# A change to a kernel

A Trainium2 kernel in raw Bass. Each change is traced through the code before it is run; then its result is given, and at the end why.

## The inputs

From the reference program:

~~~python
kernel_name = 'mk_metaformer_d1_conv_nchw128_r2_fd9990'
~~~

The reference program's inputs, by name, type and shape:

~~~text
x: float32 [16, 64, 36, 100]
L0_conv_w_d: float32 [64, 64, 1, 9]
L0_conv_w_u: float32 [64, 64, 1, 9]
L0_conv_w_r: float32 [64, 64, 9, 1]
L0_conv_w_l: float32 [64, 64, 9, 1]
L0_ffn_router_w: float32 [64, 8]
L0_ffn_router_b: float32 [8]
L0_ffn_expert_w: float32 [8, 64, 64]
L0_ffn_expert_b: float32 [8, 64]
~~~

## The kernel

This version passes the check below.

~~~python
from contextlib import ExitStack
import concourse.bass as bass
from concourse import mybir
F32 = mybir.dt.float32
F32R = mybir.dt.float32r
ALU = mybir.AluOpType
ACT = mybir.ActivationFunctionType
AX = mybir.AxisListType
def metaformer_kernel(nc, x, w_d, w_u, w_r, w_l, router_w, router_b, expert_w, expert_b, out):
    B, C, H, W = x.shape
    TAPS = w_d.shape[-1]
    E = expert_w.shape[0]
    P = 2 * C
    HP, WP = H // 2, W // 2
    SH = TAPS // 2 + 1
    SHIFTS = [0, -1, 1, -2, 2]
    TAPE = TAPS + 1
    G = 2
    BG = B // G
    REG = B * W
    NV, NH = BG * WP, HP * BG
    CH = 4
    BC = B // CH
    NC = REG // CH
    TN = 128
    TILES = -(-REG // TN)
    TAIL = REG - (TILES - 1) * TN
    NG = TILES * 2
    BIG = 1.0e30
    ctx = ExitStack()
    with ctx:
        def sb(name, shape, dt=F32):
            return ctx.enter_context(nc.sbuf_tensor(name, shape, dt))
        def sem(name):
            return ctx.enter_context(nc.semaphore(name))
        act_buf = sb("act_buf", [P, HP * REG])
        rows = act_buf[:, :].rearrange("p (h b w) -> p h b w", h=H, b=B)
        cols = act_buf[:, :].rearrange("p (j b w) -> p j b w", j=HP, b=B)
        x_in = sb("x_in", [P, 2, B, W])
        parts = sb("parts", [P, 2 * 2 * REG], F32R)
        nwv = SH * P
        vw = parts[:, 0:4 * nwv].rearrange("p (k l s m) -> p k l s m", k=2, l=2, s=SH)
        NPAD = BG * (WP + 2)
        carry = parts[:, 4 * nwv:4 * nwv + 2 * G * NPAD].rearrange("p (l g b w) -> p l g b w", l=2, g=G, b=BG)
        tok = parts[:, :].rearrange("p (s l n) -> p s l n", s=2, l=2)
        NSM = NG * E
        scratch = sb("scratch", [P, 2 * E * P + 6 * NSM])
        raw_w = scratch[:, 0:4 * C * TAPS].rearrange("p (k n) -> p k n", k=4)
        tape = act_buf[:, (HP * REG - 4 * C * TAPE):].rearrange("p (k t c) -> p k t c", k=4, t=TAPE)
        new_row = scratch[:, 0:2 * 2 * G * NV].rearrange("p (a q g n) -> p a q g n", a=2, q=2, g=G)
        sm = scratch[:, 2 * E * P:].rearrange("p (k n e) -> p k n e", k=6, e=E)
        logit, hit, first = (sm[:, k] for k in range(3))
        gate = [sm[:, 3], sm[:, 4]]
        logit_row = scratch[:, 2 * E * P:2 * E * P + NSM].rearrange("p (t n) -> p t n", n=2 * E)
        late = sb("late", [P, SH * 2 * P])
        hw = late[:, 0:2 * nwv].rearrange("p (k s m) -> p k s m", k=2, s=SH)
        more = sb("more", [P, E * P])
        x_parts = sb("x_parts", [P, 2, 2, NC], F32R)
        sq_parts = parts[:, 2 * 2 * REG - 2 * 2 * NC:].rearrange("p (b l n) -> p b l n", b=2, l=2)
        gated = [scratch[:, 0:E * P], scratch[:, E * P:2 * E * P], late[:, 0:E * P], more[:, :]]
        gated = [g.rearrange("p (e m) -> p e m", e=E) for g in gated]
        early = act_buf[:, (HP - 8) * REG:(HP - 8) * REG + 3 * 4 * NC].rearrange("p (k b n) -> p k b n", k=3, b=4)
        kbuf = sb("kbuf", [P, G, HP, BG])
        sq = sb("sq", [P, 2, NC])
        lnv = sb("lnv", [P, 2, NC])
        rstd = sb("rstd", [P, 2, NC])
        ident = sb("ident", [P, P])
        mean_w = sb("mean_w", [P, P])
        center_w = sb("center_w", [P, P])
        mean_r = sb("mean_r", [P, P], F32R)
        center_r = sb("center_r", [P, P], F32R)
        eps_c = sb("eps_c", [P, 3])
        rank_w = sb("rank_w", [P, NG, E])
        ew = sb("ew", [P, E * C + E])
        eb = sb("eb", [P, E * C + E])
        em = sb("em", [P, 2, E * C], F32R)
        rm = sb("rm", [P, 2, 2, E], F32R)
        best = sb("best", [P, 3, NG])
        twin = [ctx.enter_context(nc.psum_tensor(f"twin{i}", [P, 2, 512], F32)) for i in range(4)]
        banks = [twin[i // 2][:, i % 2] for i in range(8)]
        CONV = [0, 1]
        CEN, VAR = [2, 3], [4, 5]
        TLN = [4, 5]
        LOG, SUM = 6, 7
        PREP = [6, 7]
        FILL_D, FILL_V = [0, 1, 2, 3], [4, 5, 7, 4]
        ACT_TILES = (2, 4, 5, 6, 7, 8, 9, 10)
        TERMS = [(0, 0), (0, 1), (1, 0)]
        LAG = 2
        SEQ = 2 * TILES
        QUAD = 4
        GROUPS = -(-TILES // QUAD)
        def act_gates(j, p):
            return len(ACT_TILES) * j + sum(a <= p for a in ACT_TILES)
        def stage_of(k):
            k = k % SEQ
            return k % 4 if k < SEQ - 6 else (k - (SEQ - 6)) % 3
        def stage(slot, p):
            return gated[stage_of(TILES * slot + p)]
        def stage_age(slot, p):
            k = TILES * slot + p
            return next(d for d in range(1, SEQ) if stage_of(k - d) == stage_of(k))
        def later(n):
            return not isinstance(n, int) or n > 0
        SMN = 17
        GAP_STEP = 8
        EX_STEP = 12
        STEP_AT = [(7, 0), (7, 1), (7, 2), (8, 0), (8, 1), (8, 2), (9, 0), (9, 1), (9, 2), (10, 0), (10, 1), (10, 2),
                   (11, 0), (11, 1), (11, 2), (12, 0), (12, 1)]
        LOGITS_AT = (4, 5, 5, 6)
        EXP_TILE = STEP_AT[GAP_STEP - 1][0] + 1
        s_wraw_v = sem("s_wraw_v")
        s_wraw_h = sem("s_wraw_h")
        s_eraw = sem("s_eraw")
        s_x = [sem("s_x0"), sem("s_x1")]
        s_id0 = sem("s_id0")
        s_id = sem("s_id")
        s_cst = sem("s_cst")
        s_tape0 = sem("s_tape0")
        s_tape = sem("s_tape")
        s_wt = sem("s_wt")
        s_wh = sem("s_wh")
        s_wv = sem("s_wv")
        s_cmean = sem("s_cmean")
        s_em = sem("s_em")
        s_cr = sem("s_cr")
        s_xp = sem("s_xp")
        s_sqa = sem("s_sqa")
        s_sqb = sem("s_sqb")
        s_d = sem("s_d")
        s_sq = sem("s_sq")
        s_v = sem("s_v")
        s_ln = sem("s_ln")
        s_r = sem("s_r")
        s_xn = sem("s_xn")
        s_h = [sem(f"s_h{g}") for g in range(G)]
        s_l = [sem(f"s_l{g}") for g in range(G)]
        s_mm = [sem(f"s_mm{g}") for g in range(G)]
        s_new = [sem(f"s_new{g}") for g in range(G)]
        s_trv = sem("s_trv")
        s_tra = sem("s_tra")
        s_k = [sem(f"s_k{g}") for g in range(G)]
        s_hm = [sem(f"s_hm{g}") for g in range(G)]
        s_cb = [sem(f"s_cb{g}") for g in range(G)]
        s_t = sem("s_t")
        s_d2 = sem("s_d2")
        s_sq2 = sem("s_sq2")
        s_v2 = sem("s_v2")
        s_ln2 = sem("s_ln2")
        s_r2 = sem("s_r2")
        s_xn2 = sem("s_xn2")
        s_th = sem("s_th")
        s_tl = sem("s_tl")
        s_lt = sem("s_lt")
        s_sm = sem("s_sm")
        s_ex = sem("s_ex")
        s_p = sem("s_p")
        s_g = sem("s_g")
        s_ga = sem("s_ga")
        s_ps = sem("s_ps")
        s_y = sem("s_y")
        s_o = sem("s_o")
        s_out = sem("s_out")
        block = ctx.enter_context(nc.Block())
        def pair_view(dram, j, q):
            return dram.rearrange("b c (j q) w -> q j c b w", q=2)[q, j]
        def load_conv(engine, k, w):
            for q in range(2):
                engine.dma_start(raw_w[q * C:(q + 1) * C, k], w.rearrange("o i a b -> o (i a b)")).then_inc(s_wraw_v if k < 2 else s_wraw_h, 16)
        @block.sync
        def _(sp):
            def load(j, slot):
                for q in range(2):
                    sp.dma_start(x_in[q * C:(q + 1) * C, slot], pair_view(x, j, q)).then_inc(s_x[slot], 16)
            load(0, 0)
            load(1, 1)
            load_conv(sp, 2, w_r)
            load_conv(sp, 3, w_l)
            for q in range(2):
                half = slice(q * C, (q + 1) * C)
                sp.dma_start(ew[half, 0:E * C].rearrange("p (e c) -> p e c", e=E),
                              expert_w.rearrange("e d c -> d e c")).then_inc(s_eraw, 16)
                sp.dma_start(ew[half, E * C:], router_w).then_inc(s_eraw, 16)
            sp.dma_start(eb[:, 0:E * C],
                          expert_b.rearrange("(o e) c -> o (e c)", o=1).broadcast_to([P, E * C])).then_inc(s_eraw, 16)
            sp.dma_start(eb[:, E * C:], router_b.rearrange("(o e) -> o e", o=1).broadcast_to([P, E])).then_inc(s_eraw, 16)
            with sp.Fori(1, HP // 2) as i:
                for slot in range(2):
                    sp.wait_ge(s_d, 2 * CH * i - CH + CH * slot)
                    load(2 * i + slot, slot)
            for slot in range(2):
                sp.wait_ge(s_d, CH * (HP - 1 + slot))
                load(slot, slot)
            def store(j):
                sp.wait_ge(s_o, 2 + GROUPS * (j + 1))
                for q in range(2):
                    sp.dma_start(pair_view(out, j, q), cols[q * C:(q + 1) * C, j]).then_inc(s_out, 16)
            def reload(j, slot):
                sp.wait_ge(s_t, CH * (j - 1))
                load(j, slot)
            reload(2, 0)
            with sp.Fori(0, HP // 2 - 2) as i:
                for slot in range(2):
                    reload(2 * i + slot + 3, 1 - slot)
                    store(2 * i + slot)
            reload(HP - 1, 1)
            for j in range(HP - 4, HP):
                store(j)
            sp.wait_ge(s_out, HP * 32)
        @block.gpsimd
        def _(pool):
            nc.gpsimd.memset(ident[:, :], 0.0).then_inc(s_id0, 1)
            pool.wait_ge(s_id0, 1)
            nc.gpsimd.affine_select(out=ident[:, :], in_=ident[:, :], compare_op=ALU.not_equal, fill=1.0,
                                    base=0, pattern=[[-1, P]], channel_multiplier=1).then_inc(s_id, 1)
            zero = eps_c[:, 2:3]
            def split_x(slot, c, n, b):
                m = n - 2 * CH
                src = x_in[:, slot, c * BC:(c + 1) * BC].rearrange("p b w -> p (b w)")
                pool.wait_ge(s_d, n - 1)
                nc.gpsimd.tensor_tensor(x_parts[:, b, 0], src, zero.to_broadcast([P, NC]), ALU.add).then_inc(s_xp, 1)
                pool.wait_ge(s_xp, 2 * m + 1)
                nc.gpsimd.tensor_tensor(x_parts[:, b, 1], src, x_parts[:, b, 0].bitcast(F32), ALU.subtract).then_inc(s_xp, 1)
            with pool.Fori(1, HP // 2) as i:
                for slot in range(2):
                    pool.wait_ge(s_x[slot], 32 * (i + 1))
                    for c in range(CH):
                        split_x(slot, c, CH * (2 * i + slot) + c, c % 2)
            def residual(j, slot, c):
                t = cols[:, j, c * BC:(c + 1) * BC]
                nc.gpsimd.tensor_tensor(t, t, x_in[:, slot, c * BC:(c + 1) * BC], ALU.add).then_inc(s_t, 1)
            def pair_sums(j, slot, p):
                pool.wait_ge(s_g, TILES * j + p + 1)
                if p in ACT_TILES:
                    pool.wait_ge(s_ga, act_gates(j, p))
                buf = stage(slot, p)
                nc.gpsimd.tensor_tensor(buf[:, 0:4], buf[:, 0:4], buf[:, 4:8], ALU.add).then_inc(s_ps, 1)
            def region(j, slot, ahead, visit):
                for p in range(TILES):
                    if ahead is not None and p in (6, 8, 10, 12):
                        if p == 6:
                            pool.wait_ge(s_x[slot], 32 * (HP // 2 + visit))
                        residual(ahead, slot, p // 2 - 3)
                    if j is not None:
                        pair_sums(j, slot, p)
            for g in range(G):
                pool.wait_ge(s_cb[g], 2 * W - 2)
            region(None, 0, 0, 1)
            region(None, 1, 1, 1)
            region(0, 0, 2, 2)
            with pool.Fori(1, HP // 2 - 1) as i:
                region(2 * i - 1, 1, 2 * i + 1, i + 1)
                region(2 * i, 0, 2 * i + 2, i + 2)
            region(HP - 3, 1, HP - 1, HP // 2)
            region(HP - 2, 0, None, None)
            region(HP - 1, 1, None, None)
        NCST = 4 + E + 3 + 1
        @block.scalar
        def _(act):
            load_conv(act, 0, w_d)
            load_conv(act, 1, w_u)
            nc.scalar.preload_act_table_set("natural_log_exp_and_others")
            def square(n, b):
                act.wait_ge(s_d, n + 1)
                for dst in (sq_parts[:, b, 0], sq[:, b]):
                    act.activation(dst, banks[CEN[b]][:, 0:NC], ACT.Square).then_inc(s_sqa, 1)
            def inv_std(n, b):
                act.wait_ge(s_v, n + 1)
                act.wait_ge(s_xn, n + 1)
                act.activation(lnv[:, b], banks[VAR[b]][:, 0:NC], ACT.Ln, bias=eps_c[:, 0:1]).then_inc(s_ln, 1)
                act.wait_ge(s_ln, n + 1)
                act.activation(rstd[:, b], lnv[:, b], ACT.Exp, scale=-0.5).then_inc(s_r, 1)
            act.wait_ge(s_cst, NCST)
            for k in range(2 * CH + 2):
                if k < 2 * CH:
                    act.wait_ge(s_d, k + 1)
                    act.activation(early[:, 0, k % 4], banks[k % 4][:, 0:NC], ACT.Square).then_inc(s_sq, 1)
                if k >= 2:
                    act.wait_ge(s_v, k - 1)
                    if k >= 6:
                        act.wait_ge(s_xn, k - 3)
                    act.activation(early[:, 1, (k - 2) % 4], banks[4 + (k - 2) % 4][:, 0:NC], ACT.Ln,
                                   bias=eps_c[:, 0:1]).then_inc(s_ln, 1)
                    act.wait_ge(s_ln, k - 1)
                    act.activation(early[:, 2, (k - 2) % 4], early[:, 1, (k - 2) % 4], ACT.Exp,
                                   scale=-0.5).then_inc(s_r, 1)
            for n in range(8):
                k = n // 2
                act.wait_ge(s_wt, n + 1)
                lo, hi = (0, 4) if n % 2 == 0 else (4, SH)
                dst = vw[:, k, 0, lo:hi] if k < 2 else hw[:, k - 2, lo:hi]
                act.activation(dst, banks[n][:, 0:(hi - lo) * P].rearrange("p (s m) -> p s m", m=P),
                               ACT.Copy).then_inc(s_wh, 1)
            act.wait_ge(s_xn, 2 + 2 * CH)
            for g in range(G):
                act.activation(carry[:, 0, g, :, 1:WP + 1],
                               rows[:, 0, g * BG:(g + 1) * BG], ACT.Copy).then_inc(s_h[g], 1)
            def down_round(t, g):
                act.wait_ge(s_new[g], t)
                act.activation(carry[:, 0, g, :, 1:WP + 1],
                               rows[:, t, g * BG:(g + 1) * BG], ACT.Copy).then_inc(s_h[g], 1)
            def down_pair(i, norm):
                for m in range(CH):
                    if norm:
                        square(CH * (i + 2) + m, m % 2)
                    down_round(2 * i + 1 + m // G, m % G)
                    if norm:
                        inv_std(CH * (i + 2) + m, m % 2)
            with act.Fori(0, (HP - 2) // 2) as i:
                for u in range(2):
                    down_pair(2 * i + u, True)
            down_pair(HP - 2, False)
            for g in range(G):
                down_round(H - 1, g)
            def round_row(t, par, q):
                for g in range(G):
                    act.wait_ge(s_new[g], t)
                    act.activation(carry[:, 0, g, :, 1:WP + 1],
                                   new_row[:, par, q, g].rearrange("p (b w) -> p b w", b=BG), ACT.Copy).then_inc(s_h[g], 1)
            def move_cross(j, par):
                for g in range(G):
                    for q in range(2):
                        dst = cols[q * C:(q + 1) * C, j, g * BG:(g + 1) * BG].rearrange("p b (w a) -> p b w a", a=2)[:, :, :, 1 - q]
                        src = new_row[(1 - q) * C:(2 - q) * C, par, q, g].rearrange("p (b w) -> p b w", b=BG)
                        act.activation(dst, src, ACT.Copy).then_inc(s_tra, 1)
            round_row(H, 1, 0)
            act.wait_ge(s_trv, G)
            move_cross(HP - 1, 1)
            with act.Fori(0, (HP - 2) // 2) as i:
                for par in range(2):
                    t = 4 * i + 2 * par + H + 1
                    round_row(t, par, 1)
                    round_row(t + 1, par, 0)
                    move_cross(HP - 2 - par - 2 * i, par)
            round_row(2 * H - 3, 0, 1)
            for g in range(G):
                act.wait_ge(s_new[g], 2 * H - 2)
            move_cross(0, 0)
            def copy_back(u, w):
                for g in range(G):
                    act.wait_ge(s_k[g], u + 1)
                    act.activation(cols[:, :, g * BG:(g + 1) * BG, w], kbuf[:, g], ACT.Copy).then_inc(s_cb[g], 1)
            with act.Fori(1, W) as u:
                copy_back(u, u)
            with act.Fori(W, 2 * W - 2) as u:
                w = u * -1 + (2 * W - 2)
                copy_back(u, w)
            def norm_square(j, c, bank=None):
                act.wait_ge(s_d2, CH * j + c + 1)
                src = banks[TLN[c % 2] if bank is None else bank]
                act.activation(sq[:, c % 2], src[:, 0:NC], ACT.Square).then_inc(s_sq2, 1)
            def norm_std(j, c, bank=None):
                n = CH * j + c
                src = banks[TLN[1 - c % 2] if bank is None else bank]
                act.wait_ge(s_v2, n + 1)
                act.activation(lnv[:, c % 2], src[:, 0:NC], ACT.Ln, bias=eps_c[:, 1:2]).then_inc(s_ln2, 1)
                act.wait_ge(s_ln2, n + 1)
                act.activation(rstd[:, c % 2], lnv[:, c % 2], ACT.Exp, scale=-0.5).then_inc(s_r2, 1)
            def first_part(j, slot, c, bank=None):
                xn = banks[TLN[c % 2] if bank is None else bank]
                act.wait_ge(s_xn2, CH * j + c + 1)
                if c == 0 and later(j - 1):
                    act.wait_ge(s_p, TILES * (j - 1))
                act.activation(tok[:, slot, 0, c * NC:(c + 1) * NC], xn[:, 0:NC], ACT.Identity, bias=1.0).then_inc(s_th, 1)
            def exponential(j):
                act.wait_ge(s_sm, SMN * j + GAP_STEP)
                act.activation(best[:, 1], best[:, 0], ACT.Exp).then_inc(s_ex, 1)
            def gate_odd(j, slot, p):
                n = TILES * j + p
                act.wait_ge(s_sm, SMN * (j + 1))
                if later(n - stage_age(slot, p) + 1):
                    act.wait_ge(s_y, n - stage_age(slot, p) + 1)
                act.wait_ge(s_p, n + 1)
                for e in range(E):
                    last = act.activation(stage(slot, p)[:, e, C:P], twin[(TILES * slot + p) % 2][:, 1, e * C:(e + 1) * C],
                                          ACT.Copy, scale=gate[slot][:, 2 * p + 1, e:e + 1])
                last.then_inc(s_ga, 1)
            def region(j, slot, now, ahead):
                for p in range(TILES):
                    if now is not None and p == EXP_TILE:
                        exponential(now)
                    if now is not None and j is not None:
                        if p in (0, 2, 4):
                            first_part(now, 1 - slot, p // 2 + 1)
                        if p in (0, 2):
                            norm_square(now, p // 2 + 2)
                        if p in (1, 3):
                            norm_std(now, (p + 3) // 2)
                    if ahead is not None:
                        if p == 9:
                            norm_square(ahead, 0)
                        if p == 10:
                            norm_std(ahead, 0)
                        if p == 11:
                            first_part(ahead, slot, 0)
                            norm_square(ahead, 1)
                        if p == 12:
                            norm_std(ahead, 1)
                    if j is not None and p in ACT_TILES:
                        gate_odd(j, slot, p)
            norm_square(0, 0, FILL_D[0])
            for c in range(CH):
                if c < CH - 1:
                    norm_square(0, c + 1, FILL_D[c + 1])
                if c >= 2:
                    act.wait_ge(s_xn2, c - 1)
                norm_std(0, c, FILL_V[c])
                first_part(0, 0, c, FILL_D[c])
            region(None, 1, 0, 1)
            region(0, 0, 1, 2)
            with act.Fori(1, HP // 2 - 1) as i:
                region(2 * i - 1, 1, 2 * i, 2 * i + 1)
                region(2 * i, 0, 2 * i + 1, 2 * i + 2)
            region(HP - 3, 1, HP - 2, HP - 1)
            region(HP - 2, 0, HP - 1, None)
            region(HP - 1, 1, None, None)
        @block.vector
        def _(dve):
            nc.vector.memset(best[:, :, :], 0.0).then_inc(s_xn, 2)
            for edge in (0, WP + 1):
                for k in range(2):
                    nc.vector.memset(carry[:, k, :, :, edge].bitcast(F32), 0.0).then_inc(s_tape0, 1)
            for q in range(2):
                nc.vector.memset(tape[q * C:(q + 1) * C, :, (1 - q) * TAPS], 0.0).then_inc(s_tape0, 1)
            nc.vector.memset(lnv[:, 0, 0:1], 0.0).then_inc(s_o, 2)
            nc.vector.memset(lnv[:, 0, 1:2], 0.0).then_inc(s_tra, 1)
            for g in range(G):
                nc.vector.memset(lnv[:, 1, g:g + 1], 0.0).then_inc(s_cb[g], 1)
            for q in range(2):
                for a in range(2):
                    nc.vector.memset(mean_w[q * C:(q + 1) * C, a * C:(a + 1) * C],
                                     1.0 / C if a == q else 0.0).then_inc(s_cst, 1)
            for e in range(E):
                nc.vector.memset(rank_w[:, :, e], float(E - e)).then_inc(s_cst, 1)
            nc.vector.memset(eps_c[:, 0:1], 1.0e-6).then_inc(s_cst, 1)
            nc.vector.memset(eps_c[:, 1:2], 1.0e-5).then_inc(s_cst, 1)
            nc.vector.memset(eps_c[:, 2:3], 0.0).then_inc(s_cst, 1)
            dve.wait_ge(s_id, 1)
            dve.wait_ge(s_cst, 4)
            nc.vector.tensor_tensor(center_w[:, :], ident[:, :], mean_w[:, :], ALU.subtract).then_inc(s_cst, 1)
            dve.wait_ge(s_wraw_v, 4 * 16)
            dve.wait_ge(s_tape0, 6)
            def space_taps(k):
                for q in range(2):
                    nc.vector.tensor_copy(tape[q * C:(q + 1) * C, k, q:q + TAPS],
                                          raw_w[q * C:(q + 1) * C, k].rearrange("p (c t) -> p t c", t=TAPS)).then_inc(s_tape, 1)
            space_taps(0)
            space_taps(1)
            dve.wait_ge(s_cst, NCST)
            nc.vector.tensor_copy(mean_r[:, :], mean_w[:, :]).then_inc(s_cr, 1)
            nc.vector.tensor_copy(center_r[:, :], center_w[:, :]).then_inc(s_cr, 1)
            def normalise_rows(n, b, j, c, centred=None, inv=None):
                if centred is None:
                    centred, inv = banks[CEN[b]][:, 0:NC], rstd[:, b]
                dve.wait_ge(s_r, n + 1)
                for q in range(2):
                    for a in range(2):
                        half = slice(q * C, (q + 1) * C)
                        src = centred[half].rearrange("p (b w a) -> p b w a", b=BC, a=2)[:, :, :, a]
                        scl = inv[half].rearrange("p (b w a) -> p b w a", b=BC, a=2)[:, :, :, a]
                        last = nc.vector.tensor_tensor(rows[a * C:(a + 1) * C, 2 * j + q, c * BC:(c + 1) * BC],
                                                       src, scl, ALU.mult)
                last.then_inc(s_xn, 1)
            for k in range(2 * CH):
                normalise_rows(k, k % 4, k // CH, k % CH, banks[k % 4][:, 0:NC], early[:, 2, k % 4])
            dve.wait_ge(s_wraw_h, 4 * 16)
            space_taps(2)
            space_taps(3)
            for n in range(4):
                lo, hi = (0, 4) if n % 2 == 0 else (4, SH)
                dve.wait_ge(s_wh, n + 1)
                nc.vector.tensor_tensor(vw[:, n // 2, 1, lo:hi], banks[n][:, 0:(hi - lo) * P].rearrange("p (s m) -> p s m", m=P),
                                        vw[:, n // 2, 0, lo:hi].bitcast(F32), ALU.subtract).then_inc(s_wv, 1)
            for g in range(G):
                dve.wait_ge(s_h[g], 1)
                nc.vector.tensor_tensor(carry[:, 1, g, :, 1:WP + 1], rows[:, 0, g * BG:(g + 1) * BG],
                                        carry[:, 0, g, :, 1:WP + 1].bitcast(F32),
                                        ALU.subtract).then_inc(s_l[g], 1)
            dve.wait_ge(s_cmean, 1)
            dve.wait_ge(s_eraw, 6 * 16)
            nc.vector.tensor_tensor(ew[:, 0:E * C], ew[:, 0:E * C], banks[PREP[0]][:, 0:E * C], ALU.subtract).then_inc(s_em, 1)
            nc.vector.tensor_tensor(ew[:, E * C:], ew[:, E * C:], banks[PREP[1]][:, 0:E], ALU.subtract).then_inc(s_em, 1)
            dve.wait_ge(s_em, 2)
            nc.vector.scalar_tensor_tensor(ew[:, :], eb[:, :], 1.0 / C, ew[:, :], ALU.mult, ALU.add).then_inc(s_em, 1)
            dve.wait_ge(s_em, 3)
            nc.vector.tensor_copy(em[:, 0], ew[:, 0:E * C]).then_inc(s_em, 1)
            nc.vector.memset(rm[:, :, :, :].bitcast(F32), 0.0).then_inc(s_em, 1)
            dve.wait_ge(s_em, 5)
            for q in range(2):
                half = slice(q * C, (q + 1) * C)
                nc.vector.tensor_copy(rm[half, 0, q], ew[half, E * C:]).then_inc(s_em, 1)
            nc.vector.tensor_tensor(em[:, 1], ew[:, 0:E * C], em[:, 0].bitcast(F32), ALU.subtract).then_inc(s_em, 1)
            dve.wait_ge(s_em, 7)
            for q in range(2):
                half = slice(q * C, (q + 1) * C)
                nc.vector.tensor_tensor(rm[half, 1, q], ew[half, E * C:], rm[half, 0, q].bitcast(F32), ALU.subtract).then_inc(s_em, 1)
            def down_step(t, g, between):
                row = rows[:, t, g * BG:(g + 1) * BG]
                conv = banks[CONV[g]][:, 0:NV].rearrange("p (b w) -> p b w", b=BG)
                dve.wait_ge(s_mm[g], t)
                nc.vector.scalar_tensor_tensor(row, conv, 0.0, row, ALU.max, ALU.add).then_inc(s_new[g], 1)
                between()
                dve.wait_ge(s_h[g], t + 1)
                nc.vector.tensor_tensor(carry[:, 1, g, :, 1:WP + 1], row,
                                        carry[:, 0, g, :, 1:WP + 1].bitcast(F32), ALU.subtract).then_inc(s_l[g], 1)
            def down_pair(i, before, norm):
                for m in range(CH):
                    def between():
                        if norm:
                            n = CH * i + m + 1
                            dve.wait_ge(s_sqa, 2 * n)
                            nc.vector.tensor_tensor(sq_parts[:, m % 2, 1], sq[:, m % 2],
                                                    sq_parts[:, m % 2, 0].bitcast(F32), ALU.subtract).then_inc(s_sqb, 1)
                        if m == 0 and before:
                            normalise_rows(CH * (i + 1) + CH - 1, 1, i + 1, CH - 1)
                        if m > 0 and norm:
                            normalise_rows(CH * (i + 2) + m - 1, (m - 1) % 2, i + 2, m - 1)
                    down_step(2 * i + 1 + m // G, m % G, between)
            down_pair(0, False, True)
            down_pair(1, True, True)
            with dve.Fori(1, (HP - 2) // 2) as i:
                for u in range(2):
                    down_pair(2 * i + u, True, True)
            down_pair(HP - 2, True, False)
            for g in range(G):
                down_step(H - 1, g, lambda: None)
            def up_step(t, h, par, q):
                for g in range(G):
                    row = rows[:, h, g * BG:(g + 1) * BG].rearrange("p b w -> p (b w)")
                    dve.wait_ge(s_mm[g], t)
                    nc.vector.scalar_tensor_tensor(new_row[:, par, q, g], banks[CONV[g]][:, 0:NV], 0.0, row,
                                                   ALU.max, ALU.add).then_inc(s_new[g], 1)
                    dve.wait_ge(s_h[g], t + 1)
                    nc.vector.tensor_tensor(carry[:, 1, g, :, 1:WP + 1],
                                            new_row[:, par, q, g].rearrange("p (b w) -> p b w", b=BG),
                                            carry[:, 0, g, :, 1:WP + 1].bitcast(F32), ALU.subtract).then_inc(s_l[g], 1)
            def move_same(j, par):
                for g in range(G):
                    for q in range(2):
                        half = slice(q * C, (q + 1) * C)
                        dst = cols[half, j, g * BG:(g + 1) * BG].rearrange("p b (w a) -> p b w a", a=2)[:, :, :, q]
                        src = new_row[half, par, q, g].rearrange("p (b w) -> p b w", b=BG)
                        nc.vector.tensor_copy(dst, src).then_inc(s_trv, 1)
            PM = 2 * G
            for g in range(G):
                nc.vector.tensor_copy(new_row[:, 1, 1, g].rearrange("p (b w) -> p b w", b=BG),
                                      rows[:, H - 1, g * BG:(g + 1) * BG]).then_inc(s_trv, 1)
            up_step(H, H - 2, 1, 0)
            dve.wait_ge(s_trv, G)
            move_same(HP - 1, 1)
            with dve.Fori(0, (HP - 2) // 2) as i:
                h_odd = [i * -4 + (H - 3 - 2 * par) for par in range(2)]
                h_even = [i * -4 + (H - 4 - 2 * par) for par in range(2)]
                for par in range(2):
                    t = 4 * i + 2 * par + H + 1
                    if par == 1:
                        dve.wait_ge(s_tra, PM * (2 * i + 1) + 1)
                    else:
                        dve.wait_ge(s_tra, PM * 2 * i + 1)
                    up_step(t, h_odd[par], par, 1)
                    up_step(t + 1, h_even[par], par, 0)
                    move_same(HP - 2 - par - 2 * i, par)
            dve.wait_ge(s_tra, PM * (HP - 2) + 1)
            up_step(2 * H - 3, 1, 0, 1)
            for g in range(G):
                nc.vector.tensor_copy(new_row[:, 0, 0, g].rearrange("p (b w) -> p b w", b=BG),
                                      rows[:, 0, g * BG:(g + 1) * BG]).then_inc(s_new[g], 1)
            for g in range(G):
                dve.wait_ge(s_new[g], 2 * H - 2)
            move_same(0, 0)
            dve.wait_ge(s_tra, PM * HP + 1)
            dve.wait_ge(s_trv, G + PM * HP)
            for g in range(G):
                nc.vector.tensor_copy(kbuf[:, g], cols[:, :, g * BG:(g + 1) * BG, 0]).then_inc(s_k[g], 1)
            def col_step(u, w):
                for g in range(G):
                    dve.wait_ge(s_hm[g], u)
                    dve.wait_ge(s_cb[g], u)
                    nc.vector.scalar_tensor_tensor(kbuf[:, g], banks[CONV[g]][:, 0:NH].rearrange("p (j b) -> p j b", j=HP), 0.0,
                                                   cols[:, :, g * BG:(g + 1) * BG, w], ALU.max, ALU.add).then_inc(s_k[g], 1)
            with dve.Fori(1, W) as u:
                col_step(u, u)
            with dve.Fori(W, 2 * W - 2) as u:
                w = u * -1 + (2 * W - 2)
                col_step(u, w)
            def flat(j):
                return cols[:, j].rearrange("p b w -> p (b w)")
            def normalise(j, c, bank=None):
                n = CH * j + c
                xn = banks[TLN[c % 2] if bank is None else bank][:, 0:NC]
                dve.wait_ge(s_r2, n + 1)
                nc.vector.tensor_tensor(xn, xn, rstd[:, c % 2], ALU.mult).then_inc(s_xn2, 1)
            def second_part(j, slot, c, bank=None):
                xn = banks[TLN[c % 2] if bank is None else bank]
                dve.wait_ge(s_th, CH * j + c + 1)
                span = slice(c * NC, (c + 1) * NC)
                nc.vector.scalar_tensor_tensor(tok[:, slot, 1, span], xn[:, 0:NC], 1.0, tok[:, slot, 0, span].bitcast(F32),
                                               ALU.add, ALU.subtract).then_inc(s_tl, 1)
            def spread(v):
                return v.unsqueeze(2).to_broadcast([P, NG, E])
            gap, ex, inv = (best[:, k] for k in range(3))
            work = banks[LOG][:, 0:2 * NSM].rearrange("p (k n e) -> p k n e", k=2, e=E)
            small = banks[LOG][:, 2 * NSM:2 * NSM + 3 * NG].rearrange("p (k n) -> p k n", k=3)
            m1, idx, den = (small[:, k] for k in range(3))
            def softmax_steps(j, slot):
                v = nc.vector
                return [
                    lambda: v.tensor_reduce(logit_row, banks[LOG][:, 0:2 * NSM].rearrange("p (t l n) -> p t n l", l=2, n=2 * E), AX.X, ALU.add),
                    lambda: v.tensor_reduce(m1, logit, AX.X, ALU.max),
                    lambda: v.tensor_tensor(work[:, 0], logit, spread(m1), ALU.subtract),
                    lambda: v.scalar_tensor_tensor(hit, work[:, 0], 0.0, rank_w[:, :, :], ALU.is_equal, ALU.mult),
                    lambda: v.tensor_reduce(idx, hit, AX.X, ALU.max),
                    lambda: v.tensor_tensor(first, rank_w[:, :, :], spread(idx), ALU.is_equal),
                    lambda: v.scalar_tensor_tensor(work[:, 1], first, -BIG, work[:, 0], ALU.mult, ALU.add),
                    lambda: v.tensor_reduce(gap, work[:, 1], AX.X, ALU.max),
                    lambda: v.tensor_tensor(work[:, 1], work[:, 1], spread(gap), ALU.subtract),
                    lambda: v.scalar_tensor_tensor(hit, work[:, 1], 0.0, rank_w[:, :, :], ALU.is_equal, ALU.mult),
                    lambda: v.tensor_reduce(idx, hit, AX.X, ALU.max),
                    lambda: v.tensor_tensor(work[:, 0], rank_w[:, :, :], spread(idx), ALU.is_equal),
                    lambda: v.tensor_scalar(den, ex, 1.0, None, ALU.add),
                    lambda: v.reciprocal(inv, den),
                    lambda: v.tensor_tensor(work[:, 1], work[:, 0], spread(ex), ALU.mult),
                    lambda: v.tensor_tensor(work[:, 0], work[:, 1], first, ALU.add),
                    lambda: v.tensor_tensor(gate[slot], work[:, 0], spread(inv), ALU.mult),
                ]
            def softmax(j, slot, at):
                steps = softmax_steps(j, slot)
                for k in range(SMN):
                    if STEP_AT[k] == at:
                        if k == 0:
                            dve.wait_ge(s_lt, j + 1)
                        elif k == EX_STEP:
                            dve.wait_ge(s_ex, j + 1)
                        if k > 0:
                            dve.wait_ge(s_sm, SMN * j + k)
                        steps[k]().then_inc(s_sm, 1)
            def gate_tile(j, slot, p):
                n = TILES * j + p
                if p == 0:
                    dve.wait_ge(s_sm, SMN * (j + 1))
                if later(n - stage_age(slot, p) + 1):
                    dve.wait_ge(s_y, n - stage_age(slot, p) + 1)
                dve.wait_ge(s_p, n + 1)
                qs = 1 if p in ACT_TILES else 2
                src = twin[(TILES * slot + p) % 2][:, 0:qs].rearrange("p q (e c) -> p q e c", e=E)
                scl = gate[slot][:, 2 * p:2 * p + qs].unsqueeze(3).to_broadcast([P, qs, E, C])
                dst = stage(slot, p)[:, :, 0:qs * C].rearrange("p e (q c) -> p q e c", q=qs)
                nc.vector.tensor_tensor(dst, src, scl, ALU.mult).then_inc(s_g, 1)
            def add_out(j, g):
                lo, hi = g * QUAD, min((g + 1) * QUAD, TILES)
                width, off = (QUAD * TN, 0) if hi < TILES else (TAIL, TN - TAIL)
                dst = flat(j)[:, lo * TN:lo * TN + width]
                dve.wait_ge(s_y, TILES * j + hi)
                nc.vector.tensor_tensor(dst, banks[SUM][:, off:off + width], dst, ALU.add).then_inc(s_o, 1)
            def add_behind(j, p):
                for g in range(GROUPS):
                    end = min((g + 1) * QUAD, TILES) - 1 + LAG
                    if end == p:
                        add_out(j, g)
                    elif end == TILES + p and later(j):
                        add_out(j - 1, g)
            def region(j, slot, now, ahead):
                for p in range(TILES):
                    if now is not None and j is not None and p in (0, 2, 4):
                        normalise(now, p // 2 + 1)
                    if ahead is not None and p == 11:
                        normalise(ahead, 0)
                    for part in range(3):
                        if j is not None:
                            if part == 2:
                                add_behind(j, p)
                            elif part == 0:
                                gate_tile(j, slot, p)
                        if now is not None:
                            softmax(now, 1 - slot, (p, part))
                    if now is not None and j is not None and p in (0, 2, 4):
                        second_part(now, 1 - slot, p // 2 + 1)
                    if ahead is not None and p == 11:
                        second_part(ahead, slot, 0)
            for c in range(CH):
                normalise(0, c, FILL_D[c])
                second_part(0, 0, c, FILL_D[c])
            region(None, 1, 0, 1)
            region(0, 0, 1, 2)
            with dve.Fori(1, HP // 2 - 1) as i:
                region(2 * i - 1, 1, 2 * i, 2 * i + 1)
                region(2 * i, 0, 2 * i + 1, 2 * i + 2)
            region(HP - 3, 1, HP - 2, HP - 1)
            region(HP - 2, 0, HP - 1, None)
            region(HP - 1, 1, None, None)
            for g in range(GROUPS):
                if min((g + 1) * QUAD, TILES) - 1 + LAG >= TILES:
                    add_out(HP - 1, g)
        @block.tensor
        def _(pe):
            mm = nc.tensor.matmul
            def center(n, b):
                pe.wait_ge(s_xn, n + 1)
                pe.wait_ge(s_xp, 2 * (n - 2 * CH + 1))
                for l in range(2):
                    last = mm(banks[CEN[b]][:, 0:NC], center_r[:, :], x_parts[:, b, l], start=l == 0, stop=l == 1)
                last.then_inc(s_d, 1)
            def variance(n, b):
                pe.wait_ge(s_sqb, n - 2 * CH + 1)
                for l in range(2):
                    last = mm(banks[VAR[b]][:, 0:NC], mean_r[:, :], sq_parts[:, b, l], start=l == 0, stop=l == 1)
                last.then_inc(s_v, 1)
            pe.wait_ge(s_id, 1)
            pe.wait_ge(s_cst, NCST)
            for k in range(2 * CH + 1):
                if k < 2 * CH:
                    if k % CH == 0:
                        pe.wait_ge(s_x[k // CH], 32)
                    if k >= 4:
                        pe.wait_ge(s_xn, k - 1)
                    c = k % CH
                    mm(banks[k % 4][:, 0:NC], center_w[:, :],
                       x_in[:, k // CH, c * BC:(c + 1) * BC].rearrange("p b w -> p (b w)"),
                       start=True, stop=True).then_inc(s_d, 1)
                if k >= 1:
                    pe.wait_ge(s_sq, k)
                    mm(banks[4 + (k - 1) % 4][:, 0:NC], mean_w[:, :], early[:, 0, (k - 1) % 4],
                       start=True, stop=True).then_inc(s_v, 1)
            pe.wait_ge(s_xn, 2 + 2 * CH)
            for n in range(8):
                k = n // 2
                shifts = list(enumerate(SHIFTS))[0:4] if n % 2 == 0 else list(enumerate(SHIFTS))[4:SH]
                pe.wait_ge(s_tape, 2 * k + 2)
                for si, s in shifts:
                    t = 2 * s + TAPS // 2
                    taps = tape[:, k, t:t + 2].rearrange("p a c -> p (a c)")
                    last = nc.tensor.transpose(banks[n][:, (si % 4) * P:(si % 4 + 1) * P], taps, ident[:, :])
                last.then_inc(s_wt, 1)
            pe.wait_ge(s_eraw, 6 * 16)
            pe.wait_ge(s_wh, 8)
            pe.wait_ge(s_wv, 4)
            mm(banks[PREP[0]][:, 0:E * C], mean_w[:, :], ew[:, 0:E * C], start=True, stop=True)
            mm(banks[PREP[1]][:, 0:E], mean_w[:, :], ew[:, E * C:], start=True, stop=True).then_inc(s_cmean, 1)
            def row_step(t, k, g, middle=lambda: None):
                acc = banks[CONV[g]][:, 0:NV].rearrange("p (b w) -> p b w", b=BG)
                def taps(wpart, cpart, first, final):
                    for si, s in enumerate(SHIFTS):
                        lo, hi = (max(0, -s), min(WP, WP - s)) if abs(s) != 1 else (0, WP)
                        last = mm(acc[:, :, lo:hi], vw[:, k, wpart, si], carry[:, cpart, g, :, lo + s + 1:hi + s + 1],
                                  start=first and si == 0, stop=final and si == SH - 1)
                    return last
                pe.wait_ge(s_h[g], t)
                taps(0, 0, True, False)
                taps(1, 0, False, False)
                middle()
                pe.wait_ge(s_l[g], t)
                taps(0, 1, False, True).then_inc(s_mm[g], 1)
            def down_pair(i, before, norm):
                for m in range(CH):
                    n = CH * (i + 2) + m
                    def middle():
                        if m > 0 and norm or m == 0 and before:
                            variance(n - 1, (m - 1) % 2)
                    row_step(2 * i + 1 + m // G, 0, m % G, middle)
                    if norm:
                        center(n, m % 2)
            pe.wait_ge(s_cr, 2)
            down_pair(0, False, True)
            down_pair(1, True, True)
            with pe.Fori(2, HP - 2) as i:
                down_pair(i, True, True)
            down_pair(HP - 2, True, False)
            for g in range(G):
                row_step(H - 1, 0, g)
            with pe.Fori(H, 2 * H - 2) as t:
                for g in range(G):
                    row_step(t, 1, g)
            def col_step(u, k):
                for g in range(G):
                    pe.wait_ge(s_k[g], u)
                    for si, s in enumerate(SHIFTS):
                        lo, hi = max(0, -s), min(HP, HP - s)
                        last = mm(banks[CONV[g]][:, lo * BG:hi * BG], hw[:, k, si],
                                  kbuf[:, g, lo + s:hi + s].rearrange("p j b -> p (j b)"),
                                  start=si == 0, stop=si == SH - 1)
                    last.then_inc(s_hm[g], 1)
            with pe.Fori(1, W) as u:
                col_step(u, 0)
            with pe.Fori(W, 2 * W - 2) as u:
                col_step(u, 1)
            def center_tokens(j, c, bank=None):
                n = CH * j + c
                pe.wait_ge(s_t, n + 1)
                if bank is None:
                    pe.wait_ge(s_ln2, n)
                dst = banks[TLN[c % 2] if bank is None else bank]
                mm(dst[:, 0:NC], center_w[:, :], cols[:, j, c * BC:(c + 1) * BC].rearrange("p b w -> p (b w)"),
                   start=True, stop=True).then_inc(s_d2, 1)
            def variance_tokens(j, c, bank=None):
                n = CH * j + c
                pe.wait_ge(s_sq2, n + 1)
                if bank is None:
                    pe.wait_ge(s_tl, n)
                dst = banks[TLN[1 - c % 2] if bank is None else bank]
                mm(dst[:, 0:NC], mean_w[:, :], sq[:, c % 2], start=True, stop=True).then_inc(s_v2, 1)
            def tile_lo(p):
                return min(p * TN, REG - TN)
            def logits(j, slot, c):
                pe.wait_ge(s_tl, CH * j + c + 1)
                if c == 0 and later(j):
                    pe.wait_ge(s_sm, SMN * j)
                for p in range(TILES):
                    if c * NC < tile_lo(p) + TN <= (c + 1) * NC:
                        for l in range(2):
                            last = mm(banks[LOG][:, 4 * E * p:4 * E * (p + 1)], tok[:, slot, l, tile_lo(p):tile_lo(p) + TN],
                                      rm[:, :, :, :].rearrange("p l q e -> p (l q e)"), start=l == 0, stop=l == 1)
                if c == CH - 1:
                    last.then_inc(s_lt, 1)
            def experts(j, slot, p):
                n, span = TILES * j + p, slice(tile_lo(p), tile_lo(p) + TN)
                if later(n - 1):
                    pe.wait_ge(s_g, n - 1)
                if p >= 2:
                    if p - 2 in ACT_TILES:
                        pe.wait_ge(s_ga, act_gates(j, p - 2))
                elif later(j) and TILES + p - 2 in ACT_TILES:
                    pe.wait_ge(s_ga, act_gates(j - 1, TILES + p - 2))
                for k, (l, b) in enumerate(TERMS):
                    for q in range(2):
                        half = slice(q * C, (q + 1) * C)
                        last = mm(twin[(TILES * slot + p) % 2][:, q, 0:E * C], tok[half, slot, l, span], em[half, b],
                                  start=k == 0, stop=k == len(TERMS) - 1)
                last.then_inc(s_p, 1)
            def sum_experts(j, slot, p):
                n = TILES * j + p
                pe.wait_ge(s_ps, n + 1)
                if p % QUAD == 0:
                    pe.wait_ge(s_o, GROUPS * j + p // QUAD + 2)
                at = (p % QUAD) * TN
                for e in range(E // 2):
                    last = mm(banks[SUM][:, at:at + TN], stage(slot, p)[:, e], ident[:, :],
                              start=e == 0, stop=e == E // 2 - 1, is_transpose=True)
                last.then_inc(s_y, 1)
            def region(j, slot, now, ahead):
                for p in range(TILES):
                    if j is not None:
                        experts(j, slot, p)
                    if now is not None:
                        if j is not None and p in (1, 3):
                            variance_tokens(now, (p + 3) // 2)
                        if j is not None and p in (0, 2):
                            center_tokens(now, p // 2 + 2)
                        for c in range(CH):
                            if p == LOGITS_AT[c]:
                                logits(now, 1 - slot, c)
                    if ahead is not None:
                        if p == 9:
                            center_tokens(ahead, 0)
                        if p in (10, 12):
                            variance_tokens(ahead, p // 2 - 5)
                        if p == 11:
                            center_tokens(ahead, 1)
                    if j is not None:
                        if p >= LAG:
                            sum_experts(j, slot, p - LAG)
                        elif later(j):
                            sum_experts(j - 1, 1 - slot, TILES + p - LAG)
            pe.wait_ge(s_em, 10)
            center_tokens(0, 0, FILL_D[0])
            for c in range(CH):
                if c < CH - 1:
                    center_tokens(0, c + 1, FILL_D[c + 1])
                if c == CH - 1:
                    pe.wait_ge(s_ln2, 1)
                variance_tokens(0, c, FILL_V[c])
            region(None, 1, 0, 1)
            region(0, 0, 1, 2)
            with pe.Fori(1, HP // 2 - 1) as i:
                region(2 * i - 1, 1, 2 * i, 2 * i + 1)
                region(2 * i, 0, 2 * i + 1, 2 * i + 2)
            region(HP - 3, 1, HP - 2, HP - 1)
            region(HP - 2, 0, HP - 1, None)
            region(HP - 1, 1, None, None)
            for p in range(TILES - LAG, TILES):
                sum_experts(HP - 1, 1, p)
_INS = ['x', 'L0_conv_w_d', 'L0_conv_w_u', 'L0_conv_w_r', 'L0_conv_w_l',
        'L0_ffn_router_w', 'L0_ffn_router_b', 'L0_ffn_expert_w', 'L0_ffn_expert_b']
def kernel(**inputs):
    import numpy as np
    import concourse.bacc as bacc
    from concourse.bass_utils import run_bass_kernel_spmd
    nc = bacc.Bacc("TRN2", target_bir_lowering=False, num_devices=1)
    arrays, args = {}, []
    for name in _INS:
        a = np.ascontiguousarray(inputs[name])
        arrays[name] = a
        args.append(nc.dram_tensor(name, a.shape, mybir.dt.from_np(a.dtype), kind="ExternalInput").ap())
    shape = arrays['x'].shape
    args.append(nc.dram_tensor("result", shape, F32, kind="ExternalOutput").ap())
    metaformer_kernel(nc, *args)
    r = run_bass_kernel_spmd(nc, [arrays], core_ids=[0])
    return r.results[0]["result"]
~~~

## The check

Each version is built for the chip and then run in the instruction-level simulator with its race detector on. The run must end, and the outputs must be finite and agree with the reference within bounds. A version can fail by a data race, a semaphore race, a deadlock, NaN or inf, wrong values, a read of memory that it has not written, or a refusal by the build. The simulator fills memory that was never written with NaN and refuses most reads of bytes that still belong to an earlier tile.

## Change 1, to the kernel above

~~~diff
--- before.py
+++ after.py
@@ -845,6 +845,9 @@
                             variance_tokens(now, (p + 3) // 2)
                         if j is not None and p in (0, 2):
                             center_tokens(now, p // 2 + 2)
+                        if j is None and p >= 4:
+                            pe.wait_ge(s_ln2, 3)
+                            idle_turns(4, SUM)
                         for c in range(CH):
                             if p == LOGITS_AT[c]:
                                 logits(now, 1 - slot, c)
@@ -860,9 +863,14 @@
                             sum_experts(j, slot, p - LAG)
                         elif later(j):
                             sum_experts(j - 1, 1 - slot, TILES + p - LAG)
+            def idle_turns(n, bank):
+                for _ in range(2 * n):
+                    mm(banks[bank][:, 0:P], mean_r[:, :], center_r[:, :], start=True, stop=True)
             pe.wait_ge(s_em, 10)
+            idle_turns(6, LOG)
             center_tokens(0, 0, FILL_D[0])
             for c in range(CH):
+                idle_turns(4, LOG)
                 if c < CH - 1:
                     center_tokens(0, c + 1, FILL_D[c + 1])
                 if c == CH - 1:
~~~

### Trace

1. Hunks.
   - Hunk 1, PE `region`: for `j is None and p >= 4` it adds `pe.wait_ge(s_ln2, 3)` and `idle_turns(4, SUM)`. It touches bank 7 columns 0:128, `mean_r`, `center_r` and `s_ln2`.
   - Hunk 2 defines `idle_turns(n, bank)`, which issues 2n matmuls with start and stop both True. It calls it with (6, LOG) after `pe.wait_ge(s_em, 10)` and with (4, LOG) at the head of each fill iteration. It touches bank 6 columns 0:128.

2. Name binding. `region` uses `idle_turns`, which is defined further down in the same PE function. Python resolves the name at call time, and the first call, `region(None, 1, 0, 1)`, comes after the `def`. The name is bound by then.

3. Operand legality. `mean_r` and `center_r` are [P, P] F32R in SBUF. The halves of C give P = 2C = 128. The output is 128 fp32 columns, 512 bytes, inside one 2 KiB bank. Both operands are F32R, like `center_r` with `x_parts` in `center`. They are written by the DVE `tensor_copy` pair that increments `s_cr`, and PE passed `pe.wait_ge(s_cr, 2)` before `down_pair(0, ...)`. No later line writes either tensor, so these reads are ordered.

4. Could bank 6 still be read by DVE when `idle_turns(6, LOG)` starts? PREP[0] is bank 6, read by the first `ew` subtract. Increments of `s_em`: 2 subtracts, 1 `scalar_tensor_tensor` (3), copy and memset (5), two `rm` copies and `em[:, 1]` (8), two `rm` differences (10). All ten are needed for the wait, so both PREP reads have completed. Bank 6 is free.

5. Other users of bank 6 during the fill. FILL_D is banks 0 to 3 and FILL_V is 4, 5, 7, 4. `twin[... % 2]` covers banks 0 to 3 only. ACT's `norm_square`, `norm_std` and `first_part` in the fill use FILL_D and FILL_V. DVE's first touch of LOG is softmax step 0 at (7, 0), behind `dve.wait_ge(s_lt, 1)`. `s_lt` comes from `logits(0, 0, 3)` at p = 6, later in PE order than every LOG idle matmul. The Trainium skill (TensorE page) says MATMULs start and complete in program order, so no idle write can still be pending then.

6. Does leftover idle data contaminate logits? Each tile pair in `logits` begins with `start=l == 0`, at 32-column slices (E = 8, from `buf[:, 4:8]` and E // 2 sums). By the PSUM page of the Trainium skill the first matmul clears the bits and overwrites its output. DVE reads 0:2*NSM, which is TILES slices of 4E, all freshly written. The last idle write precedes them. No contamination.

7. Bank 7: `variance_tokens(0, 2, 7)` writes it, and ACT's `norm_std(0, 2, 7)` reads it through Ln. Could an idle matmul at p = 4 collide with this Ln? Fill Ln completions count c = 0, 1, 2 as `s_ln2` = 1, 2, 3, all from ACT in order. `pe.wait_ge(s_ln2, 3)` therefore holds until the bank 7 read is finished. DVE `normalise` uses FILL_D banks in the fill, and `norm_std(0, 3)` uses bank 4. Nothing else reads bank 7.

8. Does the wait hang? At p = 4 PE has already issued all four variances. ACT's third Ln needs `s_v2` >= 3 and `s_xn2` >= 1; the latter comes from DVE `normalise(0, 0)`, which needs `s_r2` >= 1 from ACT. None needs a PE instruction behind the wait. For p = 5 to 12 the value is already at least 3. `s_ln2` has one incrementing engine and is never cleared, so no second increment can satisfy the wait out of turn.

9. Bank 7 afterwards. At p = 4..12, 9 × 8 = 72 matmuls run. With `j` None, no `sum_experts` is issued and `region(None, ...)` in DVE calls no `add_behind`. The first real use is `sum_experts(0, 0, 0)` in the next region at p = 2, starting with `start=e == 0`. The first DVE read is `add_out(0, 0)` after `s_y` >= 4. PE order puts the idle writes earlier. The four 128-column slices of SUM are each written before the read, so idle data in columns 0:128 is replaced by slice 0.

10. Open groups: does an idle `start` clear bits of an unfinished group? In the fill, `center_tokens` and `variance_tokens` are single matmuls on other banks. In region None the `logits` pairs are in bank 6 and idle turns are in bank 7, issued between complete calls. Each idle matmul has K = 128, so no second row tile is involved. No group is split.

11. Weighing: no semaphore counts are altered, because idle matmuls increment nothing. The riskiest access is the bank 7 write against ACT's Ln of chunk 2, closed by `pe.wait_ge(s_ln2, 3)`; bank 6 is closed by `pe.wait_ge(s_em, 10)`. The added work costs time on PE but feeds no output. The forecast is a pass.

Verdict before the run: it passes the check (chance of passing: 95 in 100).

### Result

The version passed the check. It also gave the right result on a Trainium2 chip.

## Why change 1 passed

A near version failed with a data race:

~~~text
PsumBankConflict: PSUM bank conflict (core 0): Activation READ(twin3) and the earlier PE WRITE(twin3) both use PSUM bank 7, partitions 0-31, and nothing orders them: the earlier instruction is PE instruction #4385 and engine Activation is only synchronized with PE instructions through #4377.
Prior Instruction I-4397 :  PE Matmult out=[dt.float32@twin3_set+512:[[1024, 128], [1, 128]]] in=[dt.float32r@center_r_set:[[128, 128], [1, 128]], dt.float32r@mean_r_set:[[128, 128], [1, 128]]] start_tensor_calc=True stop_tensor_calc=True tile_size=(128, 128) tile_position=(0, 0) 
[cut]
~~~

From that version to this one:

~~~diff
--- before.py
+++ after.py
@@ -846,6 +846,7 @@
                         if j is not None and p in (0, 2):
                             center_tokens(now, p // 2 + 2)
-                        if j is None and p >= 3:
-                            idle_turns(4)
+                        if j is None and p >= 4:
+                            pe.wait_ge(s_ln2, 3)
+                            idle_turns(4, SUM)
                         for c in range(CH):
                             if p == LOGITS_AT[c]:
@@ -863,12 +864,12 @@
                         elif later(j):
                             sum_experts(j - 1, 1 - slot, TILES + p - LAG)
-            def idle_turns(n):
+            def idle_turns(n, bank):
                 for _ in range(2 * n):
-                    mm(banks[SUM][:, 0:P], mean_r[:, :], center_r[:, :], start=True, stop=True)
+                    mm(banks[bank][:, 0:P], mean_r[:, :], center_r[:, :], start=True, stop=True)
             pe.wait_ge(s_em, 10)
-            idle_turns(6)
+            idle_turns(6, LOG)
             center_tokens(0, 0, FILL_D[0])
             for c in range(CH):
-                idle_turns(4)
+                idle_turns(4, LOG)
                 if c < CH - 1:
                     center_tokens(0, c + 1, FILL_D[c + 1])
~~~

Bank 7 is both `SUM` and `FILL_V[2]`. `variance_tokens(0, 2, 7)` writes it and Activation's Ln in `norm_std(0, 2, 7)` reads it. An idle matmul placed later in PE order can overtake that read unless PE waits for it. `act.wait_ge(s_v2, n + 1)` is no help here: Activation waits on that semaphore, not PE.

In the near version, the fill idle turns wrote `banks[SUM]`. After chunk 2's variance, the next PE instructions are the c = 3 batch `idle_turns(4)`, eight matmuls, before `pe.wait_ge(s_ln2, 1)`. The message shows Activation synchronized through #4377 and the conflicting write at #4385, exactly eight later, which fits that batch. The message does not name the Activation instruction, but by the code the Ln of `norm_std(0, 2, 7)` is the only Activation read of bank 7 after the idle matmuls begin. The batches at p = 3, 4 and 5 also lacked a wait for the third Ln; no run shows them alone.

Here the fill batches go to `LOG`, bank 6, whose earlier DVE readers finished before `pe.wait_ge(s_em, 10)`. The later bank 7 batches follow `pe.wait_ge(s_ln2, 3)`, which is the third Ln's completion. The message sets the bank rule, and the PSUM page of the Trainium skill agrees. Idle data is replaced by `start` matmuls before `s_lt` or `s_y` releases DVE.

The trace in hindsight. The forecast was right. Step 7 decided it by finding the Ln of chunk 2 as the bank 7 reader and `pe.wait_ge(s_ln2, 3)` as its closure; step 4 closed bank 6 with the recounted ten increments.

Step 8 is incomplete, though its conclusion stands. It gives `s_xn2` >= 1 for the third Ln, but `first_part(0, 0, 1)` stands earlier in Activation's order and needs `s_xn2` >= 2, so `normalise(0, 1)` must finish too. That needs no PE instruction behind the new wait. In step 9, 9 × 8 = 72 holds. The passing run settles the hang question of step 8 and the bank conflicts of steps 4 to 7 in the simulator; the chip gave the right result as well.

To carry over. When filler matmuls are added on PE, list every other engine that still reads or writes the chosen PSUM bank at each insertion point, and check that PE itself waits on that access's completion, not on a semaphore that only the other engine waits for.
